# Decoder layer: reordered setup weight folds, their buffer-release semaphores, the split zero fill, and the VectorE order inside the attention step

A Trainium2 kernel in raw Bass, reviewed for correctness before it was run.

## The reference

~~~python
import numpy as np
import jax
import jax.numpy as jnp
def _softmax(x, axis=-1):
    return jax.nn.softmax(x, axis=axis)
def _gelu(x):
    return jax.nn.gelu(x, approximate=True)
def _silu(x):
    return jax.nn.silu(x)
def _sigmoid(x):
    return jax.nn.sigmoid(x)
def _layernorm(x, axis=-1, eps=1e-05):
    m = jnp.mean(x, axis=axis, keepdims=True)
    v = jnp.var(x, axis=axis, keepdims=True)
    return (x - m) / jnp.sqrt(v + eps)
def _scatter_add(tgt, idx, src, axis=0):
    return tgt.at[idx].add(src)
def _segment_sum(src, seg, n):
    return jax.ops.segment_sum(src, seg, n)
kernel_name = 'mk_decoder_preln_d1_seqx_r2_945b1c'
def setup_inputs(seed: int=0):
    np.random.seed(seed)
    _w = jnp.asarray
    def _rec_inputs():
        import jax
        import jax.numpy as jnp
        _rk = jax.random.key(seed)
        x = -0.0002928 + 1 * jax.random.normal(jax.random.fold_in(_rk, 1), (4, 1024, 512), jnp.float32)
        _lenS = 1024 - jax.random.randint(jax.random.fold_in(_rk, 7), (4,), 0, max(1, 1024 // 4) + 1, jnp.int32)
        _lenS2 = 64 - jax.random.randint(jax.random.fold_in(_rk, 8), (4,), 0, max(1, 64 // 4) + 1, jnp.int32)
        _ctx_1024P = jax.random.normal(jax.random.fold_in(_rk, 11), (4, 16, 512), jnp.float32)
        _ctx_1024c = jax.random.dirichlet(jax.random.fold_in(_rk, 511), 0.3 * jnp.ones((16,), jnp.float32), (4, 64))
        _ctx_1024t = jnp.einsum('bsk,bkd->bsd', _ctx_1024c, _ctx_1024P)
        _ctx_1024t = _ctx_1024t * jax.lax.rsqrt(jnp.mean(jnp.square(_ctx_1024t)) + 1e-12) * 0.953939
        ctx_1024 = -1.39393e-06 + 0.999914 * (_ctx_1024t + 0.3 * jax.random.normal(jax.random.fold_in(_rk, 611), (4, 64, 512), jnp.float32))
        _validS = jnp.arange(1024)[None, :] < _lenS[:, None]
        _validS2 = jnp.arange(64)[None, :] < _lenS2[:, None]
        _causal = jnp.tril(jnp.ones((1024, 1024), dtype=bool))
        mask_Bx1xSxS2_ik1 = jnp.where(jnp.broadcast_to(_validS2[:, None, None, :], (4, 1, 1024, 64)), 1, 0).astype(jnp.int32)
        return (x, ctx_1024, mask_Bx1xSxS2_ik1)
    x, ctx_1024, mask_Bx1xSxS2_ik1 = _rec_inputs()
    def _L0_attn_setup():
        import jax, jax.numpy as jnp
        import numpy as np
        B, S, E, H, BS = (4, 2048, 512, 512, 128)
        key = jax.random.key(seed)
        k1, k2, k3, k4 = jax.random.split(key, 4)
        x = jax.random.normal(k1, (B, S, E), dtype=jnp.float32)
        W_qkv = jax.random.normal(k2, (E, 3 * H), dtype=jnp.float32) * E ** (-0.5)
        W_out = jax.random.normal(k3, (H, H), dtype=jnp.float32) * H ** (-0.5)
        b_out = jax.random.normal(k4, (H,), dtype=jnp.float32) * 0.01
        return {'x': x, 'W_qkv': W_qkv, 'W_out': W_out, 'b_out': b_out}
    _L0_attn_all = _L0_attn_setup()
    _L0_attn_in = {k: v for k, v in _L0_attn_all.items() if k in ('W_qkv', 'W_out', 'b_out')}
    del _L0_attn_all
    def _L0_xattn_setup():
        import jax, jax.numpy as jnp
        import numpy as np
        HIDDEN = 512
        HEADS = 16
        HEAD_DIM = HIDDEN // HEADS
        SCALE = HEAD_DIM ** (-0.5)
        NEG_INF = -1000000000.0
        def _split_heads(x):
            B, S, _ = x.shape
            return x.reshape(B, S, HEADS, HEAD_DIM).transpose(0, 2, 1, 3)
        key = jax.random.key(seed)
        ks = jax.random.split(key, 12)
        B, Sq, Sk = (2, 1024, 1024)
        inp = {'query': jax.random.normal(ks[0], (B, Sq, HIDDEN), jnp.float32), 'key': jax.random.normal(ks[1], (B, Sk, HIDDEN), jnp.float32), 'value': jax.random.normal(ks[2], (B, Sk, HIDDEN), jnp.float32), 'mask': jax.random.randint(ks[3], (B, 1, Sq, Sk), 0, 2, jnp.int32), 'Wq': jax.random.normal(ks[4], (HIDDEN, HIDDEN), jnp.float32) * 0.02, 'bq': jax.random.normal(ks[5], (HIDDEN,), jnp.float32) * 0.02, 'Wk': jax.random.normal(ks[6], (HIDDEN, HIDDEN), jnp.float32) * 0.02, 'bk': jax.random.normal(ks[7], (HIDDEN,), jnp.float32) * 0.02, 'Wv': jax.random.normal(ks[8], (HIDDEN, HIDDEN), jnp.float32) * 0.02, 'bv': jax.random.normal(ks[9], (HIDDEN,), jnp.float32) * 0.02, 'Wo': jax.random.normal(ks[10], (HIDDEN, HIDDEN), jnp.float32) * 0.02}
        return inp
    _L0_xattn_all = _L0_xattn_setup()
    _L0_xattn_in = {k: v for k, v in _L0_xattn_all.items() if k in ('Wq', 'bq', 'Wk', 'bk', 'Wv', 'bv', 'Wo')}
    del _L0_xattn_all
    def _L0_ffn_setup():
        import jax, jax.numpy as jnp
        import numpy as np
        N_EMBD = 512
        N_STATE = 2048
        key = jax.random.key(seed)
        k_x, k_w1, k_b1, k_w2, k_b2 = jax.random.split(key, 5)
        x = jax.random.normal(k_x, (4, 1024, N_EMBD), dtype=jnp.float32)
        w1 = jax.random.normal(k_w1, (N_EMBD, N_STATE), dtype=jnp.float32) * (1.0 / np.sqrt(N_EMBD))
        b1 = jax.random.normal(k_b1, (N_STATE,), dtype=jnp.float32) * 0.02
        w2 = jax.random.normal(k_w2, (N_STATE, N_EMBD), dtype=jnp.float32) * (1.0 / np.sqrt(N_STATE))
        b2 = jax.random.normal(k_b2, (N_EMBD,), dtype=jnp.float32) * 0.02
        return {'x': x, 'w1': w1, 'b1': b1, 'w2': w2, 'b2': b2}
    _L0_ffn_all = _L0_ffn_setup()
    _L0_ffn_in = {k: v for k, v in _L0_ffn_all.items() if k in ('w1', 'b1', 'w2', 'b2')}
    del _L0_ffn_all
    return {'x': x, 'ctx_1024': ctx_1024, 'mask_Bx1xSxS2_ik1': mask_Bx1xSxS2_ik1, 'L0_attn_W_qkv': _L0_attn_in['W_qkv'], 'L0_attn_W_out': _L0_attn_in['W_out'], 'L0_attn_b_out': _L0_attn_in['b_out'], 'L0_xattn_Wq': _L0_xattn_in['Wq'], 'L0_xattn_bq': _L0_xattn_in['bq'], 'L0_xattn_Wk': _L0_xattn_in['Wk'], 'L0_xattn_bk': _L0_xattn_in['bk'], 'L0_xattn_Wv': _L0_xattn_in['Wv'], 'L0_xattn_bv': _L0_xattn_in['bv'], 'L0_xattn_Wo': _L0_xattn_in['Wo'], 'L0_ffn_w1': _L0_ffn_in['w1'], 'L0_ffn_b1': _L0_ffn_in['b1'], 'L0_ffn_w2': _L0_ffn_in['w2'], 'L0_ffn_b2': _L0_ffn_in['b2']}
def reference(x, ctx_1024, mask_Bx1xSxS2_ik1, L0_attn_W_qkv, L0_attn_W_out, L0_attn_b_out, L0_xattn_Wq, L0_xattn_bq, L0_xattn_Wk, L0_xattn_bk, L0_xattn_Wv, L0_xattn_bv, L0_xattn_Wo, L0_ffn_w1, L0_ffn_b1, L0_ffn_w2, L0_ffn_b2):
    import jax
    import jax.numpy as jnp
    def _L0_attn_ref(x, W_qkv, W_out, b_out):
        import jax, jax.numpy as jnp
        import numpy as np
        B, S, E, H, BS = (4, 2048, 512, 512, 128)
        b, s, e = x.shape
        h = W_out.shape[1]
        nb = s // BS
        qkv = x @ W_qkv
        q, k, v = jnp.split(qkv, 3, axis=-1)
        def blk(t):
            return t.reshape(b, nb, BS, h)
        scale = h ** (-0.5)
        scores = jnp.einsum('bnqd,bnkd->bnqk', blk(q), blk(k)) * scale
        causal = jnp.tril(jnp.ones((BS, BS), dtype=bool))
        scores = jnp.where(causal, scores, -jnp.inf)
        scores = scores - jnp.max(scores, axis=-1, keepdims=True)
        p = jnp.exp(scores)
        p = p / (jnp.sum(p, axis=-1, keepdims=True) + 1e-06)
        out = jnp.einsum('bnqk,bnkd->bnqd', p, blk(v)).reshape(b, s, h)
        return out @ W_out.T + b_out
    def _L0_xattn_ref(query, key, value, mask, Wq, bq, Wk, bk, Wv, bv, Wo):
        import jax, jax.numpy as jnp
        import numpy as np
        HIDDEN = 512
        HEADS = 16
        HEAD_DIM = HIDDEN // HEADS
        SCALE = HEAD_DIM ** (-0.5)
        NEG_INF = -1000000000.0
        def _split_heads(x):
            B, S, _ = x.shape
            return x.reshape(B, S, HEADS, HEAD_DIM).transpose(0, 2, 1, 3)
        B, Sq, _ = query.shape
        q = _split_heads(query @ Wq.T + bq)
        k = _split_heads(key @ Wk.T + bk)
        v = _split_heads(value @ Wv.T + bv)
        scores = jnp.einsum('bhqd,bhkd->bhqk', q, k) * SCALE
        scores = jnp.where(mask == 0, NEG_INF, scores)
        attn = jax.nn.silu(scores)
        out = jnp.einsum('bhqk,bhkd->bhqd', attn, v)
        out = out.transpose(0, 2, 1, 3).reshape(B, Sq, HIDDEN)
        return out @ Wo.T
    def _L0_ffn_ref(x, w1, b1, w2, b2):
        import jax, jax.numpy as jnp
        import numpy as np
        N_EMBD = 512
        N_STATE = 2048
        h = jax.nn.gelu(jnp.einsum('bse,eh->bsh', x, w1) + b1, approximate=False)
        return jnp.einsum('bsh,he->bse', h, w2) + b2
    x = x + _L0_attn_ref(_layernorm(x, axis=-1), L0_attn_W_qkv, L0_attn_W_out, L0_attn_b_out)
    x = x + _L0_xattn_ref(_layernorm(x, axis=-1), ctx_1024, ctx_1024, mask_Bx1xSxS2_ik1, L0_xattn_Wq, L0_xattn_bq, L0_xattn_Wk, L0_xattn_bk, L0_xattn_Wv, L0_xattn_bv, L0_xattn_Wo)
    x = x + _L0_ffn_ref(_layernorm(x, axis=-1), L0_ffn_w1, L0_ffn_b1, L0_ffn_w2, L0_ffn_b2)
    return x
_drawn_inputs = setup_inputs
def setup_inputs(seed=0):
    import zlib
    import numpy as np
    out = dict(_drawn_inputs(seed))
    spreads = {}
    factors = {'L0_attn_b_out': 6.182, 'L0_xattn_bq': 3.485, 'L0_ffn_b1': 5.32, 'L0_ffn_b2': 3.717}
    for name, (base, spread) in spreads.items():
        noise = np.random.default_rng([zlib.crc32(name.encode()), seed]).standard_normal(out[name].shape)
        drawn = base * np.exp(spread * noise) if base else spread * noise
        out[name] = jnp.asarray(drawn.astype(out[name].dtype))
    for name, factor in factors.items():
        out[name] = (out[name] * factor).astype(out[name].dtype)
    return out
~~~

## The kernel before

This version passed the check below.

Parts that the change does not touch are left out, as marked.

~~~python
import concourse.bass as bass
from concourse import mybir
from contextlib import ExitStack
P = 128
BATCH, SEQ, E = 4, 1024, 512
EC = E // P
TILE = 512
NB = TILE // P
TILES = BATCH * SEQ // TILE
TILES_PER_BATCH = SEQ // TILE
KEYS = 64
HEADS, HEAD_DIM = 16, 32
PAIRS = HEADS // 2
HEADS_PER_CHUNK = P // HEAD_DIM
FF = 2048
FC = FF // P
LN_EPS = 1e-5
DEN_EPS = 1e-6
SELF_SCALE = float(E) ** -0.5
CROSS_SCALE = float(HEAD_DIM) ** -0.5
MASKED = -3.0e38
WARM_UP = 9
STAGES = 3
SQUARE = 32
LINE = 128
VALUE_BANK = (5, 6, 7, 0)
SELF_BANK = (4, 3)
PROB_BANK = 5
KEY_BANK = (7, 0)
SCORE_BANK = (4, 5, 6, 7, 1, 2, 3, 4)
OUT_BANK = (7, 0, 1, 5)
BLOCK_BANK = (2, 3, 4, 6)
PROJ_BANK = (7, 0, 1, 5)
LAST_SCORE_BANK = (6, 7, 4, 5, 2, 6, 3, 4)
LAST_OUT_BANK = (7, 6, 4, 6)
LAST_PROJ_BANK = (0, 1, 2, 7)
FIRST_BANK = (0, 1, 5, 3)
def decoder_layer_program(nc, x, ctxT, mask, wqkvT, woutT, b_out, xwqT, bq, xwkT, bk, xwvT, bv, xwoT,
                          w1, b1, w2, b2, out):
    fp32, fp32r, i32 = mybir.dt.float32, mybir.dt.float32r, mybir.dt.int32
    ALU, ACT, AX = mybir.AluOpType, mybir.ActivationFunctionType, mybir.AxisListType
    def product(pe, out_ap, lhs, rhs, start, stop):
        pe.matmul(out_ap, lhs[1], rhs[0], start=start, stop=False)
        pe.matmul(out_ap, lhs[0], rhs[1], start=False, stop=False)
# ... lines 45 to 51 left out
    x2_dram = nc.dram_tensor("x2_dram", (TILES * NB, P, E), fp32).ap()
    keys_dram = nc.dram_tensor("keys_dram", (BATCH, P, EC * KEYS), fp32).ap()
    values_dram = nc.dram_tensor("values_dram", (BATCH, P, E), fp32).ap()
    whole = ExitStack()
    with whole:
        def names(stack):
            def sb(name, shape, dt=fp32):
                return stack.enter_context(nc.sbuf_tensor(name, shape, dt))
            def pair(name, shape):
                return sb(name + "_hi", shape, fp32r), sb(name + "_lo", shape, fp32r)
            def sem(name):
                return stack.enter_context(nc.semaphore(name))
            return sb, pair, sem
        def at(hl, *index):
            return tuple(part[(slice(None),) + index] for part in hl)
        sb, pair, sem = names(whole)
        bank = [whole.enter_context(nc.psum_tensor(f"bank{i}", [P, TILE], fp32)) for i in range(8)]
# ... lines 69 to 114 left out
        def norm_rows(dve, rows_of, mv, rstd, ln, t):
            dve.wait_ge(ln[3], t + 1)
            for i in range(NB):
                dve.tensor_scalar(zn[:, i, :], rows_of(i), mv[:, i, 0:1], rstd[:, i:i + 1],
                                  ALU.subtract, ALU.mult).then_inc(ln[4], 1)
        def transposed_rows(pe, ready, t, i, to_bank, done):
            pe.wait_ge(ready, NB * t + i + 1)
            for c in range(EC):
                last = pe.transpose(bank[to_bank][:, cols(c)], zn[:, i, cols(c)], ident[:, :])
            last.then_inc(done, 1)
        def transpose_high(act, i, from_bank, done, made, t):
            act.wait_ge(done, NB * t + i + 1)
            act.activation(zT[0][:, :, cols(i)], chunks(bank[from_bank][:, :]), ACT.Copy).then_inc(made, 1)
        def transpose_low(dve, i, from_bank, hi_made, made, t):
# ... lines 129 to 131 left out
        def transposed_chunks(pe, t, first_bank):
            pe.wait_ge(z1_ready, NB * (t + 1))
            for c in range(EC):
                for i in range(NB):
                    last = pe.transpose(bank[first_bank + c][:, cols(i)], zn[:, i, cols(c)], ident[:, :])
                last.then_inc(z1T_done, 1)
        def chunk_high(act, t, c, first_bank):
            act.wait_ge(z1T_done, EC * t + c + 1)
# ... lines 140 to 158 left out
        def load_x2(sp, t, slot, i):
            sp.dma_start(resid[:, slot, i, :], x2_dram[t * NB + i, :, :]).then_inc(x2_loaded[i], 16)
        def second_residual(dve, b, i, slot, banks=PROJ_BANK):
            dve.wait_ge(proj_done, NB * b + i + 1)
            dve.tensor_tensor(resid[:, slot, i, :], bank[banks[i]][:, :], resid[:, slot, i, :], ALU.add
                              ).then_inc(x2_ready, 1)
        QUADS = P // SQUARE
        TURNS = QUADS * QUADS
# ... lines 167 to 172 left out
        with layer:
# ... lines 174 to 197 left out
            RAWS = 2 * NB
# ... lines 199 to 202 left out
            def load_ahead(sp, n):
                for i in range(NB):
                    sp.dma_start(ahead[i], x_blocks[n * NB + i, :, :]).then_inc(ahead_loaded[i], 16)
            def stats_ahead(dve, n, blocks):
                for i in blocks:
                    dve.wait_ge(ahead_loaded[i], 16 * n)
# ... lines 209 to 211 left out
            def aggregate(dve, n, mv, ln):
                dve.wait_ge(ln1[0], NB * (n + 1))
                dve.nop(nofuse=True)
                for i in range(NB):
                    dve.bn_aggr(mv[:, i, :], stats1[:, i, :]).then_inc(ln[1], 1)
            def next_stats(dve, t, blocks):
                for i in blocks:
                    dve.wait_ge(x_loaded[i], 16 * (t + 1))
# ... lines 220 to 223 left out
            with setup:
                sb, pair, sem = names(setup)
                PARTS = 8
# ... lines 227 to 236 left out
                CHUNKS = [wqkvT[h * E + c * P:h * E + (c + 1) * P, :] for c in range(EC) for h in (0, 1)]
# ... lines 238 to 240 left out
                WO_CHUNK = len(CHUNKS) - EC
                WVO_CHUNK, VALUES_CHUNK = 2 * EC, 4 * EC
                SETUP_ONLY = 5 * EC
                TARGET = [at(part, n % PARTS) for n in range(SETUP_ONLY)]
                TARGET += [at(w, c) for w in (wk, wq, wo) for c in range(EC)]
                with nc.Block() as block:
# ... lines 247 to 252 left out
                            if n == RAWS - 1:
                                sp.dma_start(ctx_raw[:, :, :, :], ctxT.rearrange("(c p) b k -> p c b k", p=P)
                                             ).then_inc(ctx_loaded, 16)
                            if n == RAWS + NB - 1:
                                for i in range(NB):
                                    load_x(sp, 0, i)
                                load_ahead(sp, 1)
                                sp.dma_start(bk_col[:, :], bk).then_inc(bias_loaded, 16)
                                sp.dma_start(bq_col[:, :], bq).then_inc(bias_loaded, 16)
                                sp.dma_start(bv_row[:, :], bv.partition_broadcast(P)).then_inc(bias_loaded, 16)
                                sp.dma_start(bout_row[:, :], b_out.partition_broadcast(P)).then_inc(bias_loaded, 16)
                    @block.scalar
                    def _(act):
                        def split_high(n):
                            act.wait_ge(raw_loaded[n % RAWS], 16 * (n // RAWS + 1))
                            if PARTS <= n < SETUP_ONLY:
                                act.wait_ge(part_used, (n - PARTS) // 2 + 1)
                            act.activation(TARGET[n][0], raw(n), ACT.Copy).then_inc(split_hi, 1)
                        def evacuate_high(hl, banks, done, made):
                            act.wait_ge(done, 1)
                            for m in range(EC):
                                act.activation(hl[0][:, m, :], bank[banks + m][:, :], ACT.Copy).then_inc(made, 1)
                        for n in range(8):
                            split_high(n)
                        act.wait_ge(ctx_loaded, 16)
                        for d in range(2):
                            act.activation(ctx2[0][:, :, :, d, :], ctx_raw[:, :, :, :], ACT.Copy
                                           ).then_inc(ctx_hi, 1)
                        for n in range(8, 16):
                            split_high(n)
                        evacuate_high(wqk, 0, wqk_done, wqk_hi)
                        for n in range(16, 24):
# ... lines 285 to 291 left out
                    def _(dve):
                        def split_low(n):
                            dve.wait_ge(split_hi, n + 1)
                            dve.tensor_tensor(TARGET[n][1], raw(n), f(TARGET[n][0]), ALU.subtract
                                              ).then_inc(split_lo, 1)
                        def evacuate_low(hl, banks, hi, made):
                            for m in range(EC):
                                dve.wait_ge(hi, m + 1)
# ... lines 300 to 317 left out
                        for n in range(16, 20):
                            split_low(n)
                        evacuate_low(wvo, 4, wvo_hi, wvo_lo)
                        for c in range(EC):
                            chunk_low(dve, 0, c, 0)
                        for n in range(20, WO_CHUNK):
                            split_low(n)
                        stats_ahead(dve, 1, range(NB))
                        aggregate(dve, 1, mv1, ln1)
                        dve.wait_ge(bias_loaded, 64)
                        for b in range(BATCH):
                            dve.wait_ge(values_done, b + 1)
                            dve.tensor_tensor(values[b], bank[4 + b][:, :], bv_row[:, :], ALU.add)
                    @block.gpsimd
                    def _(pool):
                        for blocks in (kb_lo, kb_hi, *vb):
                            pool.memset(f(blocks[:, :, :]), 0.0).then_inc(filled, 1)
                        pool.memset(ident[:, :], 0.0).then_inc(filled, 1)
                        pool.memset(causal[:, :], 0.0).then_inc(filled, 1)
                        pool.memset(minus_half[:, :], -0.5).then_inc(filled, 1)
                        pool.wait_ge(filled, 7)
                        pool.affine_select(out=ident[:, :], in_=ident[:, :], compare_op=ALU.not_equal, fill=1.0,
                                           base=0, pattern=[[-1, P]], channel_multiplier=1).then_inc(shaped, 1)
                        pool.affine_select(out=causal[:, :], in_=causal[:, :], compare_op=ALU.is_ge, fill=MASKED,
                                           base=0, pattern=[[-1, P]], channel_multiplier=1).then_inc(shaped, 1)
                        norm_rstd(pool, mv1, ve1, rstd1, ln1, 0)
                        pool.wait_ge(shaped, 2)
                        norm_rstd(pool, mv1, ve1, rstd1, ln1, 1)
                    @block.tensor
                    def _(pe):
                        def fold(first_chunk, banks, done):
                            for c in range(EC):
                                n = first_chunk + 2 * c
                                pe.wait_ge(split_lo, n + 2)
                                for m in range(EC):
                                    last = product(pe, bank[banks + m][:, :], at(part, n % PARTS, cols(m)),
                                                   at(part, (n + 1) % PARTS), c == 0, c == EC - 1)
                                last.then_inc(part_used if c < EC - 1 else done, 1)
                                if c == EC - 1:
                                    pe.wait_ge(done, 1)
                                    pe.sem_inc(part_used, 1)
                        pe.wait_ge(filled, 1)
                        for _ in range(WARM_UP):
                            pe.matmul(bank[7][:, :], kb_lo[:, 0, :], kb_lo[:, 0:EC, :].rearrange("p c n -> p (c n)"),
                                      start=True, stop=True)
                        fold(0, 0, wqk_done)
                        fold(WVO_CHUNK, 4, wvo_done)
                        pe.wait_ge(shaped, 2)
                        pe.wait_ge(wqk_lo, EC)
                        transposed_chunks(pe, 0, 0)
                        pe.wait_ge(ctx_lo, 2)
                        for b in range(BATCH):
                            pe.wait_ge(wvo_lo, b + 1)
                            for c in range(EC):
                                if b == 0:
                                    pe.wait_ge(split_lo, VALUES_CHUNK + c + 1)
                                last = product(pe, bank[4 + b][:, :], at(ctx2, c, b),
                                               at(part, (VALUES_CHUNK + c) % PARTS), c == 0, c == EC - 1)
                            last.then_inc(values_done, 1)
            both = ExitStack()
            with both:
                sb, pair, sem = names(both)
                yv = pair("yv", [P, EC, TILE])
                HALVES = cols(0, P // 2), cols(1, P // 2)
# ... lines 382 to 404 left out
                BLOCKS, SECOND = [], []
# ... lines 406 to 413 left out
                for h in range(HEADS_PER_CHUNK):
                    r = cols(h % 2, KEYS)
                    BLOCKS.append((
                        tuple(v[r, :, :].rearrange("p (m o) n -> p m o n", o=2)[:, :, h // 2, cols(h, HEAD_DIM)]
                              for v in vb),
                        values_now[r, :].rearrange("p (m h e) -> p m h e", m=EC, e=HEAD_DIM)[:, :, h, :]))
                def self_scores(i, part_):
                    return bank[SELF_BANK[i // 2]][:, :].rearrange(
                        "p (i s n) -> p i s n", i=2, s=2)[:, i % 2, part_, :]
# ... lines 423 to 439 left out
                with nc.Block() as block:
                    @block.sync
                    def _(sp):
# ... lines 443 to 455 left out
                        sp.dma_start(b2_row[:, :], b2.partition_broadcast(P)).then_inc(b_loaded, 16)
                        def step(a, b, par):
                            if b is not None:
                                sp.wait_ge(kv_ready, len(BLOCKS) * (b + 1))
# ... lines 460 to 463 left out
                            if b is not None:
                                sp.wait_ge(s2_masked, PAIRS * (b + 1))
                                load_mask(b + 1)
                            if isinstance(a, int) and a == TILES - 1:
# ... lines 468 to 493 left out
                    def _(pool):
                        def silu_low(b, j):
                            pool.wait_ge(attn_full, PAIRS * b + j + 1)
                            pool.tensor_tensor(attn[1][:, j % 4, :], act_in[:, j % 3, :], f(attn[0][:, j % 4, :]),
                                               ALU.subtract).then_inc(attn_lo, 1)
                        def step(a, b, par):
                            if more(a):
                                pool.wait_ge(z1_ready, NB * (a + 2))
# ... lines 502 to 521 left out
                    def _(act):
# ... lines 523 to 525 left out
                        def v_high(a, i):
                            act.wait_ge(v_done, NB * a + i + 1)
                            act.activation(yv[0][:, i, :], bank[VALUE_BANK[i]][:, :], ACT.Copy).then_inc(v_hi, 1)
                        def o_high(b, m, banks=OUT_BANK):
                            act.wait_ge(o_done, EC * b + m + 1)
                            act.activation(qo[0][:, m, :], bank[banks[m]][:, :], ACT.Copy).then_inc(o_hi, 1)
                        def silu(b, j):
                            act.wait_ge(s2_masked, PAIRS * b + j + 1)
                            act.activation(attn[0][:, j % 4, :], act_in[:, j % 3, :], ACT.Silu)
                            act.activation(act_in[:, j % 3, :], act_in[:, j % 3, :], ACT.Silu
# ... lines 536 to 545 left out
                        def z1_high(c):
                            act.activation(zT[0][:, c, :], z1_cols[:, c, :], ACT.Copy).then_inc(z1T_hi, 1)
                        def step(a, b, par):
                            if b is not None:
                                keys_high(b)
# ... lines 551 to 622 left out
                    def _(dve):
# ... lines 624 to 627 left out
                        def v_low(a, i):
                            low(yv, i, VALUE_BANK[i], v_hi, v_lo, NB * a + i + 1)
                        def o_low(b, m, banks=OUT_BANK):
                            low(qo, m, banks[m], o_hi, o_lo, EC * b + m + 1)
                        def q_low(b, m):
                            for n, r in enumerate(HALVES):
                                dve.wait_ge(q_hi, 2 * (EC * b + m) + n + 1)
                                dve.scalar_tensor_tensor(qo[n][HALVES[1 - n], m, :], bank[m][r, :],
                                                         bq_col[r, m:m + 1], f(qo[n][r, m, :]), ALU.add,
                                                         ALU.subtract).then_inc(q_lo, 1)
                        def mask_scores(b, j, banks=SCORE_BANK):
                            dve.wait_ge(s2_done, PAIRS * b + j + 1)
                            if j >= 3:
                                dve.wait_ge(attn_lo, PAIRS * b + j - 2)
                            dve.scalar_tensor_tensor(act_in[:, j % 3, :], bank[banks[j]][:, :], CROSS_SCALE,
                                                     mask_f[:, :], ALU.mult, ALU.mult).then_inc(s2_masked, 1)
                        def x1_rows(i, par):
                            return resid[:, par, i, :]
                        def start_step(b):
# ... lines 647 to 653 left out
                        def rows_ahead(n, b):
# ... lines 655 to 658 left out
                            dve.nop(nofuse=True)
                        def turn(a, first_turn, count):
                            if more(a):
                                for n in range(first_turn, first_turn + count):
                                    dve.transpose(*squares(n, z1_cols)).then_inc(z1_turned, 1)
                        def mask_now(b):
                            dve.wait_ge(mask_loaded, 32 * (b + 1))
                            dve.tensor_scalar(mask_f[:, :], mask_i[:, :], 0.0, None, ALU.not_equal
                                              ).then_inc(mask_ready, 1)
                        def values_low(b):
                            dve.wait_ge(kv_hi, len(SECOND + BLOCKS) * (b + 1))
                            for (hi, lo), source in BLOCKS[HEADS_PER_CHUNK:]:
                                dve.tensor_tensor(lo, source, f(hi), ALU.subtract).then_inc(kv_ready, 1)
                        def step(a, b, par):
                            if b is not None:
                                start_step(b)
                                if more(a):
                                    rows_ahead(a + 1, b)
                                for m in range(EC - 1):
                                    q_low(b, m)
                                z1_low(a, 0)
                                q_low(b, EC - 1)
                                for c in range(1, EC):
                                    z1_low(a, c)
                                mask_now(b)
                                values_low(b)
                                dve.wait_ge(mask_ready, b + 1)
                                for j in range(3):
                                    mask_scores(b, j)
                                turn(a, 0, 2)
                                mask_scores(b, 3)
                            else:
                                rows_ahead(1, None)
                                dve.wait_ge(values_stored, 16 * BATCH)
                                dve.nop(nofuse=True)
                                turn(a, 0, 2)
                            turn(a, 2, 2)
                            for m in range(EC):
                                low(yv, m, m, y_hi, y_lo, EC * a + m + 1)
                                if m == 2:
                                    turn(a, 4, 2)
                            turn(a, 6, 4)
                            for i in range(NB):
                                if i == 2:
                                    turn(a, 10, 2)
                                if i % 2 == 0:
                                    dve.wait_ge(s1_done, 2 * a + i // 2 + 1)
                                dve.tensor_tensor(prob[:, i, :], self_scores(i, 0), causal[:, :], ALU.add
                                                  ).then_inc(s1_large, 1)
                            for i in range(NB):
                                dve.wait_ge(s1_large, NB * a + i + 1)
                                dve.tensor_tensor(prob[:, i, :], self_scores(i, 1), prob[:, i, :], ALU.add
                                                  ).then_inc(s1_masked, 1)
                            dve.wait_ge(s1_masked, NB * (a + 1))
                            dve.reduce_max(nmax[:, :], prob[:, :, :], AX.X, negate=True).then_inc(s1_max, 1)
                            dve.wait_ge(s1_max, a + 1)
                            dve.tensor_scalar(nbias[:, :], nmax[:, :], SELF_SCALE, None, ALU.mult
                                              ).then_inc(s1_bias, 1)
                            turn(a, 12, 2)
                            dve.wait_ge(s1_exp, NB * (a + 1))
                            dve.tensor_scalar(den[:, :], sums[:, :], DEN_EPS, None, ALU.add).then_inc(s1_den, 1)
                            dve.wait_ge(s1_den, a + 1)
                            dve.reciprocal(rden[:, :], den[:, :]).then_inc(s1_rden, 1)
                            dve.wait_ge(s1_rden, a + 1)
                            for i in range(NB):
                                dve.tensor_scalar(prob[:, i, :], prob[:, i, :], rden[:, i:i + 1], None, ALU.mult
                                                  ).then_inc(prob_ready, 1)
                            if b is not None:
                                for i in range(2):
                                    v_low(a, i)
                                    o_low(b, i)
                                for j in range(4, 7):
                                    mask_scores(b, j)
                            else:
                                for i in range(NB):
                                    v_low(a, i)
                            turn(a, 14, 2)
                            dve.wait_ge(pT_hi, a + 1)
                            dve.tensor_tensor(probT[1][:, :], bank[PROB_BANK][:, :], f(probT[0][:, :]), ALU.subtract
                                              ).then_inc(pT_lo, 1)
                            if b is not None:
                                mask_scores(b, 7)
                                v_low(a, 2)
                                v_low(a, 3)
                            dve.wait_ge(x_biased, NB * (a + 1))
                            for i in range(NB):
                                dve.wait_ge(pv_done, NB * a + i + 1)
                                if b is not None and not first(b):
                                    dve.wait_ge(x2_stored[i], 16 * b)
                                dve.tensor_tensor(x1_rows(i, par), bank[BLOCK_BANK[i]][:, :], x_in[:, i, :],
                                                  ALU.add).then_inc(x1_ready, 1)
                            dve.wait_ge(x1_ready, NB * (a + 1))
                            dve.nop(nofuse=True)
                            for i in range(NB):
                                if b is not None and i in (1, 2):
                                    o_low(b, i + 1)
                                dve.bn_stats(stats[:, i, :], x1_rows(i, par)).then_inc(ln2[0], 1)
                            dve.wait_ge(ln2[0], NB * (a + 1))
                            dve.nop(nofuse=True)
                            for i in range(NB):
                                dve.bn_aggr(mv2[:, i, :], stats[:, i, :]).then_inc(ln2[1], 1)
                            if twice_more(a):
                                stats_ahead(dve, a + 2, (0, 1))
                            elif not more(a):
                                next_stats(dve, TILES, (0, 1))
                            norm_rows(dve, lambda i: x1_rows(i, par), mv2, rstd2, ln2, a)
                            if b is not None:
                                second_residual(dve, b, 0, 1 - par)
                                second_residual(dve, b, 1, 1 - par)
                            if twice_more(a):
                                stats_ahead(dve, a + 2, (2, 3))
                                aggregate(dve, a + 2, mv1, ln1)
                            elif not more(a):
                                next_stats(dve, TILES, (2, 3))
                            if b is not None:
                                second_residual(dve, b, 2, 1 - par)
                            for i in range(NB):
                                transpose_low(dve, i, BLOCK_BANK[i], z2T_hi, z2T_lo, a)
                            if b is not None:
                                second_residual(dve, b, 3, 1 - par)
                        def last_step(b):
                            aggregate(dve, TILES, mv3, ln3)
                            start_step(b)
                            dve.wait_ge(z2T_done, NB * (b + 1))
                            norm_rows(dve, lambda i: x_in[:, i, :], mv3, rstd3, ln3, 0)
                            q_low(b, 0)
                            values_low(b)
                            q_low(b, 1)
                            mask_now(b)
                            dve.wait_ge(mask_ready, b + 1)
                            mask_scores(b, 0, LAST_SCORE_BANK)
                            mask_scores(b, 1, LAST_SCORE_BANK)
                            q_low(b, 2)
# ... lines 792 to 810 left out
                    def _(pe):
                        def project(to_bank, lhs, rhs, done):
                            for c in range(EC):
                                last = product(pe, bank[to_bank][:, :], lhs(c), rhs(c), c == 0, c == EC - 1)
                            last.then_inc(done, 1)
                        def value_rows(i):
                            project(VALUE_BANK[i], lambda c: at(zT, c, cols(i)), lambda c: at(wvo, c), v_done)
                        def cross_scores(m, banks=SCORE_BANK):
                            for n in range(2):
                                j = 2 * m + n
                                pe.matmul(bank[banks[j]][:, :], kb_lo[:, j, :], qo[n][:, m, :],
                                          start=True, stop=False)
                                pe.matmul(bank[banks[j]][:, :], kb_hi[:, j, :], qo[n][:, m, :],
                                          start=False, stop=True).then_inc(s2_done, 1)
                        def cross_output(b, m, banks=OUT_BANK):
                            pe.wait_ge(attn_lo, PAIRS * b + 2 * m + 2)
                            for n in range(2):
                                j = 2 * m + n
                                last = product(pe, bank[banks[m]][:, :], at(vb, j), at(attn, j % 4),
                                               n == 0, n == 1)
                            last.then_inc(o_done, 1)
                        def output_share(i, c, banks=PROJ_BANK):
                            last = product(pe, bank[banks[i]][:, :], at(qo, c, cols(i)), at(wo, c),
                                           c == 0, c == EC - 1)
                            if c == EC - 1:
                                last.then_inc(proj_done, 1)
                        def queries(b, chunks_):
                            pe.wait_ge(z2T_lo, NB * (b + 1))
                            for m in chunks_:
                                if m < 2 and not first(b):
                                    pe.wait_ge(x2_ready, NB * b - 2 + m)
                                project(m, lambda c: at(wq, c, cols(m)), lambda c: at(zT, c), q_done)
                        def step(a, b, par):
                            if b is not None:
                                queries(b, range(EC))
# ... lines 846 to 851 left out
                            for m, c in [(m, 0) for m in range(EC)] + [(m, c) for m in range(EC)
# ... lines 853 to 859 left out
                                if c == EC - 1:
                                    last.then_inc(y_done, 1)
                            if b is not None:
                                pe.wait_ge(s2_masked, PAIRS * b + 4)
                            value_rows(0)
                            pe.wait_ge(y_lo, EC * (a + 1))
                            for i in range(NB):
# ... lines 867 to 871 left out
                                if i % 2 == 1:
                                    last.then_inc(s1_done, 1)
                            value_rows(1)
                            if b is not None:
# ... lines 876 to 886 left out
                            for i in range(NB):
                                last = pe.transpose(bank[PROB_BANK][:, cols(i)], prob[:, i, :], ident[:, :])
                            last.then_inc(pT_done, 1)
                            if b is not None:
                                for i in (2, 3):
# ... lines 892 to 894 left out
                            if b is not None:
                                pe.wait_ge(s2_masked, PAIRS * (b + 1))
                            for i in range(NB):
                                pe.wait_ge(v_lo, NB * a + max(i, 1) + 1)
# ... lines 899 to 910 left out
                            else:
                                for m in range(EC):
# ... lines 913 to 915 left out
                                    if m % 2 == 1:
                                        last.then_inc(keys_done, 1)
                            for i in range(NB):
                                transposed_rows(pe, z2_ready, a, i, BLOCK_BANK[i], z2T_done)
# ... lines 920 to 922 left out
                        def last_step(b):
# ... lines 924 to 933 left out
                            pe.wait_ge(q_lo, 2 * (EC * b + 3))
                            pe.wait_ge(s2_masked, PAIRS * b + 2)
                            cross_scores(2, LAST_SCORE_BANK)
                            pe.wait_ge(kv_ready, len(BLOCKS) * (b + 1))
                            cross_output(b, 0, LAST_OUT_BANK)
                            pe.wait_ge(q_lo, 2 * (EC * b + 4))
                            pe.wait_ge(s2_masked, PAIRS * b + 4)
                            cross_scores(3, LAST_SCORE_BANK)
                            transposed_rows(pe, z3_ready, 0, 2, FIRST_BANK[2], z3T_done)
                            pe.wait_ge(s2_masked, PAIRS * b + 6)
                            cross_output(b, 1, LAST_OUT_BANK)
                            pe.wait_ge(z3T_lo, 2)
                            pe.wait_ge(o_lo, EC * b + 1)
                            for i in range(NB):
                                output_share(i, 0, LAST_PROJ_BANK)
                            pe.wait_ge(s2_masked, PAIRS * (b + 1))
                            pe.wait_ge(o_lo, EC * b + 2)
                            for i in range(NB):
# ... lines 952 to 961 left out
        with feed:
# ... lines 963 to 973 left out
            DOWNS = FC - 1
            FIRST_TURN, TURNS_AT_ONCE = 8, 2
# ... lines 976 to 983 left out
            with nc.Block() as block:
                @block.sync
                def _(sp):
                    def step(t, more, par):
                        if splits_weights(t):
                            for i in range(NB):
# ... lines 990 to 1016 left out
                def _(pool):
# ... lines 1018 to 1025 left out
                    def split_w2(c):
# ... lines 1027 to 1030 left out
                        pool.tensor_tensor(w2p[1][:, c, :], w2_raw[:, s, :], f(w2p[0][:, c, :]), ALU.subtract
                                           ).then_inc(w2_lo, 1)
                    def step(t, more, par):
                        if splits_weights(t):
                            for c in range(FC):
# ... lines 1036 to 1047 left out
                def _(act):
                    def step(t, more, par):
                        for c in range(FC):
                            if splits_weights(t) and c + 2 < FC:
# ... lines 1052 to 1068 left out
                def _(dve):
                    def step(t, more, par):
                        for c in range(FC):
                            if splits_weights(t) and c == 0:
# ... lines 1073 to 1107 left out
                def _(pe):
                    def up(t, c):
# ... lines 1110 to 1113 left out
                        for k in range(EC):
                            last = product(pe, bank[4 + c % 3][:, :], w1_chunk(c, k), at(zT, k),
                                           k == 0, k == EC - 1)
                        last.then_inc(up_done, 1)
                    def down(t, c):
                        if splits_weights(t):
# ... lines 1120 to 1141 left out
def kernel(x, ctx_1024, mask_Bx1xSxS2_ik1, L0_attn_W_qkv, L0_attn_W_out, L0_attn_b_out, L0_xattn_Wq, L0_xattn_bq,
# ... lines 1143 to 1160 left out
    for name, value in laid_out.items():
        a = np.ascontiguousarray(value)
        arrays[f"in_{name}"] = a
        args.append(nc.dram_tensor(f"in_{name}", a.shape, mybir.dt.from_np(a.dtype), kind="ExternalInput").ap())
    args.append(nc.dram_tensor("out_dram", (BATCH, SEQ, E), mybir.dt.float32, kind="ExternalOutput").ap())
# ... lines 1166 to 1169 left out
~~~

## The change

The setup folds start their high-by-high products as soon as the high halves of two weight chunks exist, and add the two cross products once the low halves arrive. The fold's completion semaphore doubles as the release of its last two part slots, so TensorE no longer stalls to bump `part_used`. Zeroing `kb_lo` in two pieces lets a slightly shorter warm-up begin earlier. In the attention step, VectorE makes the mask and the low value halves while it would otherwise wait for the last query chunk, spreads the 32x32 transposes differently, and brings the second layer norm's low halves ahead of the look-ahead statistics.

~~~diff
--- before.py
+++ after.py
@@ -18,9 +18,9 @@
 DEN_EPS = 1e-6
 SELF_SCALE = float(E) ** -0.5
 CROSS_SCALE = float(HEAD_DIM) ** -0.5
 MASKED = -3.0e38
-WARM_UP = 9
+WARM_UP = 8
 STAGES = 3
 SQUARE = 32
 LINE = 128
 VALUE_BANK = (5, 6, 7, 0)
@@ -264,10 +264,12 @@
                     @block.scalar
                     def _(act):
                         def split_high(n):
                             act.wait_ge(raw_loaded[n % RAWS], 16 * (n // RAWS + 1))
-                            if PARTS <= n < SETUP_ONLY:
-                                act.wait_ge(part_used, (n - PARTS) // 2 + 1)
+                            if n in (WVO_CHUNK + 2 * EC - 2, WVO_CHUNK + 2 * EC - 1):
+                                act.wait_ge(wqk_done, 1)
+                            elif PARTS <= n < SETUP_ONLY:
+                                act.wait_ge(part_used, (n - PARTS) // 2 + (1 if n < WVO_CHUNK + 2 * EC else 0))
                             act.activation(TARGET[n][0], raw(n), ACT.Copy).then_inc(split_hi, 1)
                         def evacuate_high(hl, banks, done, made):
                             act.wait_ge(done, 1)
                             for m in range(EC):
@@ -329,14 +331,14 @@
                             dve.wait_ge(values_done, b + 1)
                             dve.tensor_tensor(values[b], bank[4 + b][:, :], bv_row[:, :], ALU.add)
                     @block.gpsimd
                     def _(pool):
-                        for blocks in (kb_lo, kb_hi, *vb):
-                            pool.memset(f(blocks[:, :, :]), 0.0).then_inc(filled, 1)
+                        for blocks in (kb_lo[:, 0:EC, :], kb_lo[:, EC:PAIRS, :], *(part_[:, :, :] for part_ in (kb_hi, *vb))):
+                            pool.memset(f(blocks), 0.0).then_inc(filled, 1)
                         pool.memset(ident[:, :], 0.0).then_inc(filled, 1)
                         pool.memset(causal[:, :], 0.0).then_inc(filled, 1)
                         pool.memset(minus_half[:, :], -0.5).then_inc(filled, 1)
-                        pool.wait_ge(filled, 7)
+                        pool.wait_ge(filled, 8)
                         pool.affine_select(out=ident[:, :], in_=ident[:, :], compare_op=ALU.not_equal, fill=1.0,
                                            base=0, pattern=[[-1, P]], channel_multiplier=1).then_inc(shaped, 1)
                         pool.affine_select(out=causal[:, :], in_=causal[:, :], compare_op=ALU.is_ge, fill=MASKED,
                                            base=0, pattern=[[-1, P]], channel_multiplier=1).then_inc(shaped, 1)
@@ -347,16 +349,19 @@
                     def _(pe):
                         def fold(first_chunk, banks, done):
                             for c in range(EC):
                                 n = first_chunk + 2 * c
+                                pe.wait_ge(split_hi, n + 2)
+                                for m in range(EC):
+                                    pe.matmul(bank[banks + m][:, :], part[0][:, n % PARTS, cols(m)],
+                                              part[0][:, (n + 1) % PARTS, :], start=c == 0, stop=False)
                                 pe.wait_ge(split_lo, n + 2)
                                 for m in range(EC):
-                                    last = product(pe, bank[banks + m][:, :], at(part, n % PARTS, cols(m)),
-                                                   at(part, (n + 1) % PARTS), c == 0, c == EC - 1)
+                                    pe.matmul(bank[banks + m][:, :], part[1][:, n % PARTS, cols(m)],
+                                              part[0][:, (n + 1) % PARTS, :], start=False, stop=False)
+                                    last = pe.matmul(bank[banks + m][:, :], part[0][:, n % PARTS, cols(m)],
+                                                     part[1][:, (n + 1) % PARTS, :], start=False, stop=c == EC - 1)
                                 last.then_inc(part_used if c < EC - 1 else done, 1)
-                                if c == EC - 1:
-                                    pe.wait_ge(done, 1)
-                                    pe.sem_inc(part_used, 1)
                         pe.wait_ge(filled, 1)
                         for _ in range(WARM_UP):
                             pe.matmul(bank[7][:, :], kb_lo[:, 0, :], kb_lo[:, 0:EC, :].rearrange("p c n -> p (c n)"),
                                       start=True, stop=True)
@@ -673,16 +678,17 @@
                             if b is not None:
                                 start_step(b)
                                 if more(a):
                                     rows_ahead(a + 1, b)
-                                for m in range(EC - 1):
-                                    q_low(b, m)
+                                q_low(b, 0)
+                                q_low(b, 1)
+                                mask_now(b)
+                                q_low(b, 2)
+                                values_low(b)
                                 z1_low(a, 0)
                                 q_low(b, EC - 1)
                                 for c in range(1, EC):
                                     z1_low(a, c)
-                                mask_now(b)
-                                values_low(b)
                                 dve.wait_ge(mask_ready, b + 1)
                                 for j in range(3):
                                     mask_scores(b, j)
                                 turn(a, 0, 2)
@@ -695,13 +701,13 @@
                             turn(a, 2, 2)
                             for m in range(EC):
                                 low(yv, m, m, y_hi, y_lo, EC * a + m + 1)
                                 if m == 2:
-                                    turn(a, 4, 2)
-                            turn(a, 6, 4)
+                                    turn(a, 4, 1)
+                            turn(a, 5, 4)
                             for i in range(NB):
                                 if i == 2:
-                                    turn(a, 10, 2)
+                                    turn(a, 9, 2)
                                 if i % 2 == 0:
                                     dve.wait_ge(s1_done, 2 * a + i // 2 + 1)
                                 dve.tensor_tensor(prob[:, i, :], self_scores(i, 0), causal[:, :], ALU.add
                                                   ).then_inc(s1_large, 1)
@@ -713,9 +719,9 @@
                             dve.reduce_max(nmax[:, :], prob[:, :, :], AX.X, negate=True).then_inc(s1_max, 1)
                             dve.wait_ge(s1_max, a + 1)
                             dve.tensor_scalar(nbias[:, :], nmax[:, :], SELF_SCALE, None, ALU.mult
                                               ).then_inc(s1_bias, 1)
-                            turn(a, 12, 2)
+                            turn(a, 11, 2)
                             dve.wait_ge(s1_exp, NB * (a + 1))
                             dve.tensor_scalar(den[:, :], sums[:, :], DEN_EPS, None, ALU.add).then_inc(s1_den, 1)
                             dve.wait_ge(s1_den, a + 1)
                             dve.reciprocal(rden[:, :], den[:, :]).then_inc(s1_rden, 1)
@@ -731,9 +737,9 @@
                                     mask_scores(b, j)
                             else:
                                 for i in range(NB):
                                     v_low(a, i)
-                            turn(a, 14, 2)
+                            turn(a, 13, 2)
                             dve.wait_ge(pT_hi, a + 1)
                             dve.tensor_tensor(probT[1][:, :], bank[PROB_BANK][:, :], f(probT[0][:, :]), ALU.subtract
                                               ).then_inc(pT_lo, 1)
                             if b is not None:
@@ -749,8 +755,10 @@
                                                   ALU.add).then_inc(x1_ready, 1)
                             dve.wait_ge(x1_ready, NB * (a + 1))
                             dve.nop(nofuse=True)
                             for i in range(NB):
+                                if i == 1:
+                                    turn(a, 15, 1)
                                 if b is not None and i in (1, 2):
                                     o_low(b, i + 1)
                                 dve.bn_stats(stats[:, i, :], x1_rows(i, par)).then_inc(ln2[0], 1)
                             dve.wait_ge(ln2[0], NB * (a + 1))
@@ -764,17 +772,17 @@
                             norm_rows(dve, lambda i: x1_rows(i, par), mv2, rstd2, ln2, a)
                             if b is not None:
                                 second_residual(dve, b, 0, 1 - par)
                                 second_residual(dve, b, 1, 1 - par)
+                            if b is not None:
+                                second_residual(dve, b, 2, 1 - par)
+                            for i in range(NB):
+                                transpose_low(dve, i, BLOCK_BANK[i], z2T_hi, z2T_lo, a)
                             if twice_more(a):
                                 stats_ahead(dve, a + 2, (2, 3))
                                 aggregate(dve, a + 2, mv1, ln1)
                             elif not more(a):
                                 next_stats(dve, TILES, (2, 3))
-                            if b is not None:
-                                second_residual(dve, b, 2, 1 - par)
-                            for i in range(NB):
-                                transpose_low(dve, i, BLOCK_BANK[i], z2T_hi, z2T_lo, a)
                             if b is not None:
                                 second_residual(dve, b, 3, 1 - par)
                         def last_step(b):
                             aggregate(dve, TILES, mv3, ln3)
~~~

## The check

The check is the build for the chip, then a run in the instruction-level simulator with its race detector on. The run must end, and the outputs must be finite and agree with the reference within bounds. The ways it can end:

A. it passes
B. a data race: two accesses to the same memory (SBUF, PSUM or DRAM) that nothing orders, a PSUM bank conflict among them
C. a semaphore race: a wait that different increments can meet, or an increment or clear that is not ordered with a wait and can change what the wait sees
D. deadlock or hang: instructions wait on each other for ever, whether the build finds the cycle, the simulator stops, or the run times out
E. NaN or inf turns up in an output or on the way
F. wrong values: finite, but they differ from the reference by more than the check allows
G. a read of memory that was never written or still holds another tile's data, or an access out of bounds
H. the build refuses the kernel: no space, an operand or instruction that the hardware rules do not allow, or a check of the builder such as low-precision accumulation
I. the chip stops the program with an error

## The review, before the run

**Part slots in setup (most rewritten counts).** Slots are `n % PARTS` with `PARTS = 8`.
- The first fold now raises `part_used` to 1, 2, 3 and then `wqk_done`. The second raises it to 4, 5, 6 and then `wvo_done`.
- Chunks 8/9, 10/11 and 12/13 wait for 1, 2 and 3, which matches the first fold's c = 0, 1, 2.
- Chunks 14/15 reuse slots 6/7, last read at c = 3 of the first fold. They wait for `wqk_done`, which that trip's last matmul increments.
- Chunks 16/17 wait for 4+0 = 4, and 18/19 for 5. These are the second fold's c = 0 (slots 0/1) and c = 1 (slots 2/3). The largest wait is 5 and the final count is 6, so no wait is unreachable.
- The low writes follow, because `split_low` waits for `split_hi >= n + 1` and ScalarE had already waited for the release.
- Only TensorE increments `part_used` now, on matmuls that complete in order. No wait can be met by a different increment.

**Early high products.** `pe.wait_ge(split_hi, n + 2)` covers chunks n and n+1, and only ScalarE increments `split_hi`, in order. The low operands are read after `split_lo >= n + 2`. The release sits on the last high-by-low matmul, after every read of both slots.

**Accumulation flags.** Each m has its own bank. `start` is on the first high-by-high product at c = 0, and `stop` is on the last high-by-low product at c = 3. All three products are present, and the slices equal what `at(part, ...)` produced.

**Removed TensorE wait.** The second fold writes banks 4–7 while banks 0–3 are evacuated. Bank 7's warm-up is earlier on the same engine. Banks 0–3 are next written after `wqk_lo >= EC`, and banks 4–7 after `wvo_lo >= b + 1`.

**Zero fill.** Two `kb_lo` halves, `kb_hi`, two `vb` parts and three constants make 8 increments, matching `pool.wait_ge(filled, 8)`. The warm-up reads `kb_lo[:, 0:EC, :]` only, which the first memset covers.

**Transposes.** The new turns are 0–1, 2–3, 4, 5–8, 9–10, 11–12, 13–14 and 15, so each of the 16 runs once. The last still precedes `norm_rows`, which overwrites `zn`, on the same queue. `z1_cols` is first overwritten after the last `z1_low`. Nothing shown between turns 14 and 15 waits for the full `z1_turned` count.

**Earlier mask.** `mask_now(b)` needs the load that SP issues after `s2_masked >= PAIRS * b`, which is the previous step's work. `mask_f` is used only by VectorE in the code shown, and the previous `mask_scores` are ahead of it in the queue. `mask_ready` is still waited for before the first new use.

**Earlier values (least trusted).** `values_low` now waits for every `kv_hi` of the step before `z1_low` and the fourth `q_low`.
- A cycle needs ScalarE to place the value copies after something that depends on those two, such as evacuating `yv`. Most of that queue is left out.
- The old order already put `values_low` before any mask score. Query and `z1` high copies depend on `q_done` and on earlier turns, not on the low halves. A cycle therefore looks unlikely.
- Overwriting `vb` is safe: the previous step's `o_low(b, 3)` waited on `o_hi`, which followed `o_done`.

**Statistics moved later.** `stats_ahead` and `aggregate` now follow `transpose_low`, which needs `z2T_hi` from ScalarE. That chain starts at `norm_rows` and does not need `mv1`. The `ln1[0]` counts are unchanged. `second_residual` keeps its order 0, 1, 2, 3, so the `x2_ready` thresholds `NB * b - 2 + m` still name blocks 1 and 2.

**Numerics.** Only the order of fp32 additions in the folds changes.

Chances: A 89%, B 3%, C 1%, D 4%, E 0.5%, F 1%, G 0.5%, H 0.5%, I 0.5%.

Forecast: A

## The result

The version failed with a data race.

~~~text
RaceCondition: Single-core race (core 0)
WRITE(z1_cols) without proper synchronization with prior op READ(z1_cols) which is DVE instruction #159, but this WRITE is only synchronized with DVE instructions through #152.
Prior Instruction I-1847 : DVE TensorTensor wait:S[z1T_hi]>=5 out=[dt.float32r@zT_set+2048:[[4096, 128], [1, 512]]] in=[dt.float32@z1_cols_set:[[2048, 128], [1, 512]], dt.float32@zT_set:[[4096, 128], [1, 512]]] op=AluOpType.subtract  update:S[z1T_lo]++1
Current Instruction I-1865 : DVE StreamTranspose out=[dt.float32@z1_cols_set:[[2048, 32], [128, 4], [512, 4], [1, 32]]] in=[dt.float32@zn_set:[[2048, 32], [128, 16], [1, 32]]]  update:S[z1_turned]++1
~~~

## The repair

A later version passed the same check. Against the failing version:

~~~diff
--- before.py
+++ after.py
@@ -685,18 +685,20 @@
                                 q_low(b, 2)
                                 values_low(b)
                                 z1_low(a, 0)
                                 q_low(b, EC - 1)
                                 for c in range(1, EC):
                                     z1_low(a, c)
                                 dve.wait_ge(mask_ready, b + 1)
                                 for j in range(3):
                                     mask_scores(b, j)
+                                dve.wait_ge(z1T_lo, EC * (a + 1))
+                                dve.nop(nofuse=True)
                                 turn(a, 0, 2)
                                 mask_scores(b, 3)
                             else:
                                 rows_ahead(1, None)
                                 dve.wait_ge(values_stored, 16 * BATCH)
                                 dve.nop(nofuse=True)
                                 turn(a, 0, 2)
                             turn(a, 2, 2)
                             for m in range(EC):
~~~

## Why

The race is a write after a read, both on VectorE. `z1_low(a, c)` reads chunk c of `z1_cols`, and `turn(a, 0, 2)` then overwrites `z1_cols` with transposes for the next tile. `turn` contains no wait of its own.

Before the change the order in the `b is not None` branch was: the four `z1_low`, then `mask_now(b)`, `values_low(b)` and `dve.wait_ge(mask_ready, b + 1)`. `mask_now` increments `mask_ready` on VectorE. Waiting for it therefore proved `mask_now` finished, and with it every earlier VectorE instruction, including all four `z1_low`. The wait meant for `mask_f` also protected `z1_cols`.

The change moves `mask_now(b)` ahead of `q_low(b, 2)`, `values_low(b)` and every `z1_low`. The wait is still there, but it now proves completion only up to the new place of `mask_now`.

The tool's numbers fit. Take #152 as `mask_now`.
- `q_low(b, 2)` is two instructions, #153 and #154.
- `values_low` fits as four, #155 to #158. Part of the `BLOCKS` list is left out, so the four is inferred from the fit.
- `z1_low(a, 0)` is then #159, the read the tool names.

Its wait of `z1T_hi` for 5 fits `EC * a + c + 1` with a = 1, c = 0, the first trip that takes this branch. The body of `z1_low` is left out, so this too is a fit.

The names agree, if each wait takes one number. After I-1847 come four for `q_low(b, EC - 1)`, six for the other `z1_low`, one for the `mask_ready` wait and six for three `mask_scores`. That ends at I-1864, and the first transpose of `turn(a, 0, 2)` is I-1865.

The `mask_scores` waits do not help. Scores 0 to 2 come from `cross_scores(0)` and `cross_scores(1)`. The query halves those read are written before `mask_now`. The tool's "only synchronized with DVE instructions through #152" confirms that no other path reaches further.

The repair adds `dve.wait_ge(z1T_lo, EC * (a + 1))` before `turn(a, 0, 2)`. `z1_low` increments `z1T_lo`, as the tool's prior instruction shows, so the wait is met only when all four reads of this tile are complete. It states the real dependency. It does not hang: this tile's four increments stand earlier on the same queue, and the passing run bears out the count. `dve.nop(nofuse=True)` gives the wait an instruction of its own, the form the `else` branch already uses before its `turn`. Whether the wait alone would pass was not run.

The repair shown changes nothing else, so the setup folds, the `part_used` counts, the split zero fill, the redistributed turns and the later statistics have nothing to do with this failure. Putting `mask_now` back behind the last `z1_low` should also restore the order; not run. The failing report stops at the first pair, so the evidence does not show whether later turns in the same step were exposed too.

## On a chip

Harm on a chip looks unlikely, but nothing shown settles it. The Trainium skill's VectorE page says that a next op normally starts once the pipeline has drained; the staleness it measured was for a read after a write, and one intervening VectorE op removed it. Here it is a write after a read, with three `mask_scores` between the last `z1_low` and the first transpose, a case the page does not measure.

## The review in hindsight

The review forecast a pass and gave B 3%. The step that went wrong is "`z1_cols` is first overwritten after the last `z1_low`." That is true as queue order, and queue order was accepted as the ordering without a semaphore being named.

The review had the decisive line in hand: "`mask_ready` is still waited for before the first new use." It treated that wait as a guard for `mask_f` alone. It did not ask what else the wait had covered when `mask_now` stood behind the four `z1_low`.

The code suggests that queue order alone was not relied on. VectorE waits for its own semaphores in several places, as in `dve.wait_ge(s1_max, a + 1)` and `dve.wait_ge(x1_ready, NB * (a + 1))`. The `else` branch places a wait, there on the DMA count `values_stored`, and `dve.nop(nofuse=True)` directly before its `turn(a, 0, 2)`. In the other branch the last wait on a VectorE semaphore before the turns was `mask_ready`, whose increment the diff moves ahead of the reads.

The same queue argument was used for `zn` before `norm_rows`. There the wait on `ln2[0]` does order the two, but the review did not cite it. The part-slot counts, fold flags and zero-fill count held up in the later passing version.

## What to carry to other kernels

When a compute-engine instruction that increments a semaphore moves earlier (a DMA is different, since its completion does not follow queue order), list everything that stood before it in its queue: a later wait on that semaphore may have covered any of that, not only the instruction's own output. Do this also when producer and waiter are the same engine, because the race detector here did not take queue order as synchronisation for a write after a read. Give each reused buffer a wait on the semaphore of its own readers, as the repair does with `z1T_lo`, so that reordering unrelated work cannot remove it.
